# A change to a kernel

A Trainium2 kernel in raw Bass. Each change is traced through the code before it is run; then its result is given, and at the end why.

## The inputs

From the reference program:

~~~python
kernel_name = 'mk_flamingo_gated_d4_seqx_r4_d1a5c8'
~~~

The reference program's inputs, by name, type and shape:

~~~text
x: float32 [2, 1024, 256]
ctx_1024: float32 [2, 64, 256]
fside_BxS2_0: float32 [2, 64]
mask_BxSxS2_ik1: int32 [2, 1024, 64]
g_xattn: float32 [4]
g_ffn: float32 [4]
L0_xattn_Wq: float32 [256, 256]
L0_xattn_Wk: float32 [256, 256]
L0_xattn_Wv: float32 [256, 256]
L0_xattn_Wo: float32 [256, 256]
L0_ffn_Wg: float32 [8, 256]
L0_ffn_W1: float32 [8, 256, 1024]
L0_ffn_b1: float32 [8, 1024]
L0_ffn_W2: float32 [8, 1024, 256]
L0_ffn_b2: float32 [8, 256]
L1_xattn_Wq: float32 [256, 256]
L1_xattn_Wk: float32 [256, 256]
L1_xattn_Wv: float32 [256, 256]
L1_xattn_Wo: float32 [256, 256]
L1_ffn_ln1_w: float32 [256]
L1_ffn_ln2_w: float32 [256]
L1_ffn_Wq: float32 [256, 256]
L1_ffn_bq: float32 [256]
L1_ffn_Wk: float32 [256, 64]
L1_ffn_bk: float32 [64]
L1_ffn_Wv: float32 [256, 64]
L1_ffn_bv: float32 [64]
L1_ffn_qn_w: float32 [16]
L1_ffn_kn_w: float32 [16]
L1_ffn_Wg: float32 [16, 16]
L1_ffn_bg: float32 [16]
L1_ffn_Wo: float32 [256, 256]
L1_ffn_bo: float32 [256]
L1_ffn_Wr: float32 [256, 8]
L1_ffn_br: float32 [8]
L1_ffn_W1: float32 [8, 256, 1024]
L1_ffn_b1: float32 [8, 1024]
L1_ffn_W2: float32 [8, 512, 256]
L1_ffn_b2: float32 [8, 256]
L2_xattn_Wq: float32 [256, 256]
L2_xattn_bq: float32 [256]
L2_xattn_Wk: float32 [256, 256]
L2_xattn_bk: float32 [256]
L2_xattn_Wv: float32 [256, 256]
L2_xattn_bv: float32 [256]
L2_ffn_weight_q: int8 [256, 256]
L2_ffn_weight_scale: float32 [256]
L2_ffn_bias: float32 [256]
L3_xattn_ln_media_w: float32 [256]
L3_xattn_ln_media_b: float32 [256]
L3_xattn_ln_lat_w: float32 [256]
L3_xattn_ln_lat_b: float32 [256]
L3_xattn_Wq: float32 [256, 512]
L3_xattn_Wk: float32 [256, 512]
L3_xattn_Wv: float32 [256, 512]
L3_xattn_Wout: float32 [512, 256]
L3_ffn_gate_w: float32 [16, 256]
L3_ffn_w1: float32 [16, 128, 256]
L3_ffn_w2: float32 [16, 256, 128]
L3_ffn_sfc1: float32 [512, 256]
L3_ffn_sfc2: float32 [512, 256]
L3_ffn_sfc3: float32 [256, 512]
~~~

## The kernel

This version passes the check below. Parts that the changes do not touch are left out, as marked.

~~~python
from contextlib import ExitStack
import numpy as np
import concourse.bass as bass
from concourse import mybir
ALU = mybir.AluOpType
ACT = mybir.ActivationFunctionType
AX = mybir.AxisListType
F32 = mybir.dt.float32
F32R = mybir.dt.float32r
BF16 = mybir.dt.bfloat16
I32 = mybir.dt.int32
U32 = mybir.dt.uint32
I8 = mybir.dt.int8
NT = 16
# ... lines 15 to 35 left out
class Engine:
    def __init__(self, sem):
        self.sem, self.n, self.queue, self.seen = sem, 0, [], {}
    def wait(self, *marks):
        for m in marks:
            if m is None:
                continue
            if isinstance(m, list):
                self.wait(*m)
                continue
            sem, v = m
            if self.seen.get(sem.name, 0) < v:
                self.seen[sem.name] = v
                self.queue.append(lambda e, sem=sem, v=v: e.wait_ge(sem, v))
    def op(self, fn, *marks):
        self.wait(*marks)
        self.n += 1
        self.queue.append(lambda e: fn(e).then_inc(self.sem, 1))
        return (self.sem, self.n)
    def step(self, fn, *marks):
        self.wait(*marks)
        self.queue.append(fn)
    def dma(self, lot, fn, *marks):
        self.wait(*marks)
        lot.n += 16
        self.queue.append(lambda e: fn(e).then_inc(lot.sem, 16))
# ... lines 62 to 70 left out
def bc(ap, axis, n):
    v = ap.unsqueeze(axis)
    shape = list(v.shape)
    shape[axis] = n
    return v.broadcast_to(shape)
def build(nc, d, out):
    with ExitStack() as ctx:
# ... lines 78 to 80 left out
        psum = ctx.enter_context(nc.psum_tensor("psum", [128, 8, 512], F32))
# ... lines 82 to 87 left out
        PE, ACTE, DVE, POOL, SP = (Engine(sem(n)) for n in ("pe", "act", "dve", "pool", "sp"))
# ... lines 89 to 93 left out
        def rview(off, *dims):
            return view(off, *dims, mem=rounded)
        def view(off, *dims, mem=arena):
            n = int(np.prod(dims))
            v = mem[:, off:off + n]
            if len(dims) == 1:
                return v
            names = "abcdef"[:len(dims)]
            return v.rearrange(f"p ({' '.join(names)}) -> p {' '.join(names)}",
                               **{k: s for k, s in zip(names, dims)})
        X = view(0, NT, 256)
        XN = view(4096, NT, 256)
        oXT, oAW, oW, oR, oC = 8192, 12288, 16384, 32768, 49152
        XT = view(oXT, 2, 2048)
# ... lines 108 to 126 left out
        ident, ones = cst("ident"), cst("ones")
        bank_free = [None] * 8
        def mm(o, l, r, start, stop):
            return lambda e: e.matmul(o, l, r, start=start, stop=stop, skip_group_check=True)
        def group(items, *marks):
            PE.wait(*marks)
            for f in items[:-1]:
                PE.step(f)
            return PE.op(items[-1])
# ... lines 136 to 150 left out
        for buf, rows in ((xb0, RXA), (xb1, NB1 * 128), (xb3, NB3 * 128)):
# ... lines 152 to 163 left out
        DVE.wait(t_c)
        ACTE.wait(t_c)
        PE.wait(t_c)
        POOL.wait(t_c)
# ... lines 168 to 170 left out
        DVE.wait(t_tg, t_onb, t_idb)
        PE.wait(t_onb)
# ... lines 173 to 177 left out
        def layernorm(src, dst, marks, n=1, lag=1, eps=1e-5):
# ... lines 179 to 204 left out
        def to_xt(src, marks, banks=(6, 7), cols=None, war=None, dst=XT, then=None):
            done = []
            for i in range(NT // 2):
                b = banks[i % len(banks)]
                pt = psum[:, b, :].rearrange("p (t k q) -> p t k q", t=2, k=2)
                fs = []
# ... lines 211 to 218 left out
                else:
                    for k in range(2):
                        m2 = ACTE.op(lambda e, ov=ov, pt=pt, k=k: e.activation(
                            ov[:, :, k, :], pt[:, :, k, :], ACT.Identity, bias=cols[1][:, k:k + 1],
                            scale=cols[0][:, k:k + 1]), m, war)
# ... lines 224 to 253 left out
        SMX = view(oR + 7520, 8)
        SSM = view(oR + 7528, 8)
        SRC_ = view(oR + 7536, 8)
        RC = view(oR + 7544, 2, 16)
        def xattn(L, entry):
# ... lines 259 to 263 left out
            fs = [mm(kp[:, 128 * o:128 * o + 128], Wt[:, 1, k, 128 * o:128 * o + 128], ctxT[:, k, :], k == 0, k == 1)
# ... lines 265 to 281 left out
            fs = [mm(vp[64 * h:64 * h + 64, b, :], ctxT[:, k, 64 * b:64 * b + 64], Wt[:, 2, k, :], k == 0, k == 1)
# ... lines 283 to 287 left out
            for h in range(2):
                for b in range(2):
                    ov = VP[64 * h:64 * h + 64, b, :, 16 * h:16 * h + 16]
                    iv = vp[64 * h:64 * h + 64, b, :].rearrange("p (q h c) -> p q h c", h=2, c=16)[:, :, h, :]
                    if L == 2:
                        bv = sml("bvb")[64 * h:64 * h + 64, :].rearrange("p (q h c) -> p q h c", h=2, c=16)[:, :, h, :]
                        t_v = DVE.op(lambda e, ov=ov, iv=iv, bv=bv: e.tensor_tensor(ov, iv, bv, ALU.add), m, mo)
                    else:
                        t_v = DVE.op(lambda e, ov=ov, iv=iv: e.tensor_copy(ov, iv), m, mo)
            b_[1] = t_v
            tN = normed(1 if L == 0 else 0)
            tT = to_xt(xn, tN)
            t_q = []
            for c in range(4):
                for o in range(2):
# ... lines 303 to 305 left out
                    if L == 2:
                        m = ACTE.op(lambda e, b=b, o=o, c=c: e.activation(
                            qT[:, o, 512 * c:512 * c + 512], psum[:, b, :], ACT.Identity,
                            bias=sml("bqc")[:, o:o + 1]), m, entry)
# ... lines 310 to 314 left out
            ON = view(oXT, 2, 256)
            OT = view(oXT + 512, 2, 2, 128)
            marks = {}
            def normalise(t, bank, m):
                pv = psum[:, bank, 0:272].rearrange("p (q n) -> p q n", q=8)
                rc = RC[:, t % 2, :].rearrange("p (q h) -> p q h", h=2)
                m1 = DVE.op(lambda e: e.reciprocal(rc, pv[:, :, 32:34]), m)
# ... lines 322 to 343 left out
            if L == 0:
# ... lines 345 to 347 left out
                def weigh(b, q):
# ... lines 349 to 353 left out
                    m1 = DVE.op(lambda e: e.tensor_reduce(SMX[:, q:q + 1], psum[:, bk:bk + 2, :], AX.XY, ALU.max,
                                                          negate=True), m)
                    b_[bk] = b_[bk + 1] = t_e[b, q] = ACTE.op(lambda e: e.activation(
                        ET[:, q, :].rearrange("p (a n) -> p a n", a=2), psum[:, bk:bk + 2, :], ACT.Exp,
                        bias=SMX[:, q:q + 1], accum_out=SSM[:, q:q + 1]), m1, entry, l_z.all() if b else None)
                def scale_v(b):
                    _, SSM, SRC = SMS[b]
# ... lines 361 to 383 left out
            EV = view(oR + 12288, 2, 8, 128)
# ... lines 385 to 392 left out
            tE, tEV, tn, to, tm, ts = {}, {}, {}, {}, {}, {}
# ... lines 394 to 397 left out
            def mask_top(t):
# ... lines 399 to 401 left out
                m1 = DVE.op(lambda e: e.tensor_tensor(
# ... lines 403 to 413 left out
            def turn(t):
                ms = []
                for h in range(2):
# ... lines 417 to 420 left out
                    dst = EV[:, t % 2, 4 * h:4 * h + 4, :]
# ... lines 422 to 430 left out
            def value(t):
# ... lines 432 to 452 left out
        def top(Lg, E, K, o, mark):
            LV = Lg
            OH = view(o, E, K * NT)
            EQ = view(o + 512, NT, E)
            ms = []
            M_ = view(o + 1536, 2, NT)
# ... lines 459 to 461 left out
            for k in range(K):
                m1 = DVE.op(lambda e, k=k: e.tensor_reduce(M_[:, k, :], LV, AX.X, ALU.max), m)
# ... lines 464 to 473 left out
        def ranks(OH, E, KT, o, bank, mark):
# ... lines 475 to 479 left out
            R = psum[:, bank, 0:n]
            m = group([mm(R, cst("tri"), ohf, True, False), mm(R, ones, SC, False, True)], m, bank_free[bank])
            return R.rearrange("p (e k) -> p e k", e=E), SC.rearrange("p (e k) -> p e k", e=E), m
        def blocks(SC, E, KT, NB, o, bank, mark):
# ... lines 484 to 492 left out
            m1 = DVE.op(lambda e: e.tensor_tensor(V1, INC, V0, ALU.subtract), m)
# ... lines 494 to 500 left out
        def pick(R, OH, add, E, KT, o, dst, mark, sum_only=False):
# ... lines 502 to 508 left out
        def scatter(buf, src, idx, k, lot_, marks, bound=None):
# ... lines 510 to 522 left out
        def ffn0(entry):
# ... lines 524 to 528 left out
            tT = to_xt(xn, tN, then=then)
# ... lines 530 to 541 left out
            POS, EO, IDF = view(o + 1376, 32), view(o + 1408, 32), view(o + 16200, 2, 32)
            m1 = pick(R, OH, None, 8, 32, o, POS, mr)
# ... lines 544 to 568 left out
            POOL.wait(t_is, l_z.all())
# ... lines 570 to 620 left out
            def up(e_, tx):
                ms = []
                for f in range(8):
# ... lines 624 to 629 left out
                    m2 = ACTE.op(lambda e, f=f, bk=bk, hf=hf: e.activation(
                        hf.rearrange("p (c n) -> p c n", c=2), psum[:, bk:bk + 2, 0:270], ACT.Gelu,
                        bias=sml("b1c")[:, 8 * e_ + f:8 * e_ + f + 1]), m, t_w2.get(e_ - 1), ty.get(("h", f % 2)), m7)
# ... lines 633 to 678 left out
            G = view(o + 1600, 8, 256)
            lg = [lot("lgg") for _ in range(8)]
            tr = {}
            POOL.wait(*[l.all() for l in l_y], t_ig, t_w2[7], ty["b2", 7])
# ... lines 683 to 700 left out
        def ffn1(entry):
# ... lines 702 to 704 left out
            WQ, WO1, WG = view(oA, 2, 384), view(oA + 768, 4, 256), view(oA + 1792, 128)
# ... lines 706 to 723 left out
            QT = view(oW, 16384).bitcast(BF16).rearrange("p (h n) -> p h n", h=16)
            KT = view(o + 12288, 4096).bitcast(BF16).rearrange("p (h n) -> p h n", h=4)
# ... lines 726 to 742 left out
            tT = to_xt(xn, tN)
# ... lines 744 to 748 left out
            def mul_rope(t):
# ... lines 750 to 756 left out
                cs = cst("cos").rearrange("p (t c) -> p t c", c=8)[:, t % 8, :]
                sn = cst("sin").rearrange("p (t c) -> p t c", c=8)[:, t % 8, :]
                w = st.get(("ro", t - 2))
                st["t1", t] = POOL.op(lambda e: e.tensor_tensor(T1[:, s, :].rearrange("p (h c) -> p h c", c=8), x8,
                                                                bc(cs, 1, 40), ALU.mult), m, w)
# ... lines 762 to 843 left out
            OES = [view(o + 4096, 512), view(oA, 512)]
            units = [(b, j, qc, kt) for b in range(2) for j in range(4) for qc in range(2) for kt in range(4 * qc + 4)]
# ... lines 846 to 848 left out
            def score(u):
                b, j, qc, kt = units[u]
# ... lines 851 to 871 left out
            def value(u):
                b, j, qc, kt = units[u]
# ... lines 874 to 881 left out
                if end:
                    m = DVE.op(lambda e: e.tensor_copy(OES[c % 2], psum[:, ob, :]), pv_done[u], proj, mk_.get(("g", c - 2)))
                    later.setdefault(u + 4, []).append(lambda: spread(c, m))
            def spread(c, m):
                ob, OE = 6 + c % 2, OES[c % 2]
                b, j, qc = c // 8, c // 2 % 4, c % 2
                gv = GOT[j // 2][:, j % 2, 1024 * b + 512 * qc:1024 * b + 512 * qc + 512]
                m = group([mm(psum[:, ob, :], cst("sel"), OE, True, True)], m)
                m = DVE.op(lambda e: e.reciprocal(gv, psum[:, ob, :]), m, proj)
                m = mk_["n", c] = DVE.op(lambda e: e.tensor_tensor(gv, OE, gv, ALU.mult), m)
                later.setdefault(now[0] + 3, []).append(lambda: gating(c, m, gv))
            def gating(c, m, gv):
                ob, OE = 6 + c % 2, OES[c % 2]
                m = group([mm(psum[:, ob, :], WG, gv, True, True)], m, t_wq)
                m = bank_free[ob] = ACTE.op(lambda e: e.activation(OE, psum[:, ob, :], ACT.Exp, bias=NBG, scale=-1.0),
                                            m, t_nbg)
                m = DVE.op(lambda e: e.tensor_scalar(OE, OE, 1e30, 1.0, ALU.min, ALU.add), m)
                m = DVE.op(lambda e: e.reciprocal(OE, OE), m)
                m = mk_["g", c] = DVE.op(lambda e: e.tensor_tensor(gv, gv, OE, ALU.mult), m)
                for t in range(8 * (c // 8) + 4 * (c % 2), 8 * (c // 8) + 4 * (c % 2) + 4):
                    t_o[t] = m
            PE.wait(proj)
            for u in range(len(units) + 8):
                now[0] = u
                if u < len(units):
# ... lines 907 to 909 left out
                if 2 <= u <= len(units) + 1:
                    value(u - 2)
            assert not later and len(mk_) == 32
            t_sc = pe_exp[len(units) - 1]
# ... lines 914 to 921 left out
            for g in range(4):
                for t in range(4 * g, 4 * g + 4):
                    bk = 2 + t % 4
                    t_wo = group([mm(psum[:, bk, 0:256], GOT[j // 2][:, j % 2, 128 * t:128 * t + 128], WO1[:, j, :],
# ... lines 926 to 929 left out
                    m = sq_mark[t] = ACTE.op(lambda e, t=t: e.activation(
                        view(o + 12288 + 256 * (t % 2), 256), xn(t), ACT.Square, accum_out=MS[:, t:t + 1]), tb_[t],
# ... lines 932 to 941 left out
            m = DVE.op(lambda e: e.tensor_tensor(BR_, BF_, BH[:, 0, :], ALU.subtract), m)
            m = DVE.op(lambda e: e.tensor_copy(BH[:, 1, :], BR_), m)
            m = DVE.op(lambda e: e.tensor_tensor(BR_, BR_, BH[:, 1, :], ALU.subtract), m)
# ... lines 945 to 948 left out
            PL, then = logits(XT, WR.rearrange("p k e -> p (k e)"), 8, 0, lm, t_wr)
            tT = to_xt(lambda t: H2[:, t, :], tH, then=then)
# ... lines 951 to 959 left out
            m = DVE.op(lambda e: e.tensor_tensor(Lg, PL, bc(sml("brb"), 1, NT), ALU.add), t_lg, tH[15])
# ... lines 961 to 968 left out
            POOL.wait(t_sl, l_z.all())
# ... lines 970 to 974 left out
            W1 = view(oW, 8, 2, 1024)
# ... lines 976 to 981 left out
            def turn(j):
                m = group([lambda e, k=k: e.transpose(psum[:, 0, 128 * k:128 * k + 128],
                                                      XG[:, j % 2, 128 * k:128 * k + 128], ident) for k in range(2)],
                          tg[j], bank_free[0])
                tt[j] = m
                for k in range(2):
                    m2 = ACTE.op(lambda e, k=k: e.activation(XGT[:, j % 2, k, :], psum[:, 0, 128 * k:128 * k + 128],
                                                             ACT.Copy, scale=sml("ln2c")[:, k:k + 1]), m, tu.get(j - 2),
# ... lines 990 to 992 left out
            def up(j):
                bk = 1 + 2 * (j % 2)
                PE.wait(t_er, t_br, tx[j], bank_free[bk], bank_free[bk + 1])
                def first(e):
                    regs[j] = e.value_load(ER[0:1, j:j + 1], min_val=0, max_val=7)
                PE.step(first)
                for c in range(2):
                    fs = [lambda e, c=c: e.matmul(
# ... lines 1001 to 1003 left out
                    for k in range(2):
                        fs.append(lambda e, c=c, k=k: e.matmul(
# ... lines 1006 to 1008 left out
                    tu[j] = group(fs, t_wu[-1])
# ... lines 1010 to 1017 left out
            def lift(j):
                m = group([lambda e, f=f: e.transpose(psum[:, 5, 128 * f:128 * f + 128],
                                                      AC[:, j % 2, 128 * f:128 * f + 128], ident) for f in range(4)],
# ... lines 1021 to 1024 left out
            def down(j):
                bk = 6 + j % 2
                fs = [lambda e: e.matmul(psum[:, bk, 0:256], onb[0:3, :],
                                         B2R[:, bass.ds(regs[j], 1), :].rearrange("p e n -> p (e n)"),
                                         start=True, stop=False, skip_group_check=True)]
                for f in range(4):
                    fs.append(lambda e, f=f: e.matmul(
# ... lines 1032 to 1034 left out
                tyo[j] = group(fs, tat[j], t_w2, bank_free[bk])
                m = ACTE.op(lambda e: e.activation(Y[:, j % 2, :], psum[:, bk, 0:256], ACT.Copy), tyo[j], ty.get(j - 2),
# ... lines 1037 to 1054 left out
            G = view(o, 8, 256)
            lg = [lot("lgg") for _ in range(8)]
            tr = {}
            POOL.wait(*[l.all() for l in l_y], tu[NB1 - 1])
            mg = {}
            def fetch(t):
                mg[t] = gather(yb1, SLI, t, G[:, t % 8, :], lg[t % 8], tr.get(t - 8))
            def combine(t):
                s = t % 8
                m = DVE.op(lambda e: e.tensor_tensor(G[:, s, :], G[:, s, :], xn(t), ALU.add), mg[t], tb_[t])
                tr[t] = DVE.op(lambda e: e.scalar_tensor_tensor(
                    out=xs(t), in0=G[:, s, :], scalar=gate, in1=xs(t), op0=ALU.mult, op1=ALU.add), m)
# ... lines 1067 to 1072 left out
        def ffn2(entry):
# ... lines 1074 to 1079 left out
            AMX, XSC, INV = view(o + 512, NT), view(o + 528, NT), view(o + 544, NT)
            Q1, QH = view(o + 1024, 2, 4, 256), view(o + 3072, 1024).bitcast(BF16).rearrange("p (s n) -> p s n", s=2)
            QTT = view(o + 4096, 4, 128).bitcast(BF16).rearrange("p s (k n) -> p s k n", k=2)
            V = view(o + 4608, 4, 256)
            MAG = 12582912.0
            tN = normed(1)
            st = {}
            def quantise(g):
                c, s = slice(4 * g, 4 * g + 4), g % 2
                q1 = Q1[:, s].rearrange("p t n -> p (t n)")
                m = DVE.op(lambda e: e.tensor_reduce(AMX[:, c], XN[:, c, :], AX.X, ALU.max, apply_absolute_value=True),
# ... lines 1091 to 1093 left out
                for i in range(4):
                    t = 4 * g + i
                    m1 = DVE.op(lambda e, t=t, i=i: e.tensor_scalar(Q1[:, s, i, :], xn(t), INV[:, t:t + 1], MAG, ALU.mult,
                                                                    ALU.add), m, st.get(("q", g - 2)))
                m = DVE.op(lambda e: e.tensor_scalar(q1, q1, MAG, -128.0, ALU.subtract, ALU.max), m1)
                st["q", g] = DVE.op(lambda e: e.tensor_scalar(QH[:, s, :], q1, 127.0, None, ALU.min),
                                    m, st.get(("t", 4 * g - 5)))
            def turn(t):
                g, i, s = t // 4, t % 4, t % 2
                pb = psum[:, s, 0:128].bitcast(BF16)
                m = group([lambda e, k=k: e.transpose(pb[:, 128 * k:128 * k + 128],
                                                      QH[:, g % 2, 256 * i + 128 * k:256 * i + 128 * k + 128], idb)
                           for k in range(2)], st["q", g], bank_free[s])
                st["t", t] = m
                bank_free[s] = st["e", t] = ACTE.op(lambda e: e.activation(
                    QTT[:, t % 4, :, :].rearrange("p k n -> p (k n)"), pb, ACT.Copy), m, st.get(("m", t - 4)), entry)
            def product(t):
                po = psum[:, 2 + t % 4, 0:256]
                m = group([mm(po, QTT[:, t % 4, k, :], WB[:, k, :], k == 0, k == 1) for k in range(2)],
                          st["e", t], t_wb, bank_free[2 + t % 4])
                st["m", t] = m
                bank_free[2 + t % 4] = m = DVE.op(lambda e: e.scalar_tensor_tensor(
                    out=V[:, t % 4, :], in0=po, scalar=XSC[:, t:t + 1], in1=sml("wsb"), op0=ALU.mult, op1=ALU.mult),
                    m, st.get(("x", t - 4)))
                st["b", t] = POOL.op(lambda e: e.tensor_tensor(V[:, t % 4, :], V[:, t % 4, :], sml("q8b"), ALU.add), m)
            def add(t):
                st["x", t] = DVE.op(lambda e: e.scalar_tensor_tensor(
                    out=xs(t), in0=V[:, t % 4, :], scalar=gate, in1=xs(t), op0=ALU.mult, op1=ALU.add), st["b", t])
                put_x(t, st["x", t])
            quantise(0)
            for i in range(NT + 4):
                if i % 4 == 0 and i + 4 < NT:
                    quantise(i // 4 + 1)
                for f, lag in ((turn, 0), (product, 2), (add, 4)):
                    if 0 <= i - lag < NT:
                        f(i - lag)
        def xattn3(entry):
            gate = TG[:, 3:4]
# ... lines 1132 to 1146 stand in the diff
            l_cx = lot("lcx")
            m = SP.dma(l_cx, lambda e: e.dma_start(CN, d["ctx"]), entry)
            m = DVE.op(lambda e: e.bn_stats(ST[:, 0, :], CN), m, tN[15])
            m = DVE.op(lambda e: e.bn_aggr(MV[:, 0, :], ST[:, 0, :]), m)
            m = rstd(0, 1, 1.0, 1e-5, m, MV[:, :, 1], RS)
            m = DVE.op(lambda e: e.tensor_scalar(CN, CN, MV[:, 0, 0:1], RS[:, 0:1], ALU.subtract, ALU.mult), m)
            m_c = group([lambda e, k=k: e.transpose(psum[:, 0, 128 * k:128 * k + 128], CN[:, 128 * k:128 * k + 128], ident)
                       for k in range(2)], m, bank_free[0])
            tN = layernorm_all(xn, xn, tN)
            tT = to_xt(xn, tN, cols=(sml("lwc"), sml("lbc")))
            for k in range(2):
                t_ct = ACTE.op(lambda e, k=k: e.activation(CT[:, k, :], psum[:, 0, 128 * k:128 * k + 128], ACT.Identity,
                                                           bias=sml("mbc")[:, k:k + 1], scale=sml("mwc")[:, k:k + 1]),
                               m_c, entry, tT[15])
            bank_free[0] = t_ct
            marks = {}
            ring = [0]
            side = [0]
            def evac(dst, src, *ms):
                side[0] += 1
# ... lines 1167 to 1230 stand in the diff
                    g, bk = 8 * b + t, 2 * (u % 2)
                    sv = psum[:, bk:bk + 2, :].rearrange("p a n -> p (a n)")
# ... lines 1233 to 1239 stand in the diff
                    sv = psum[:, bk:bk + 2, :].rearrange("p a n -> p (a n)")
                    nm = NM[:, g, h:h + 1]
                    m2 = ACTE.op(lambda e: e.activation(P[:, u % 3, 0:1024], sv, ACT.Exp, bias=nm,
                                                        scale=0.125, accum_out=SM[:, g, h:h + 1]),
# ... lines 1244 to 1253 stand in the diff
                        bk = 4 + turns[0] % 2
                        turns[0] += 1
                        rows = 128 if g < 2 else 64
                        m = group([lambda e, i=i, bk=bk, i0=i0, rows=rows: e.transpose(
# ... lines 1258 to 1266 stand in the diff
                            m2 = DVE.op(lambda e, dst=dst, src=src: e.tensor_copy(dst, src), w)
                        bank_free[bk] = m2
                        ms.append(m2)
                    marks["tr", u] = m
                def value(n, i0, i1):
                    h, qc = n % 8, n // 8
                    fs = []
# ... lines 1274 to 1301 stand in the diff
                              marks["on", t], bank_free[7])
                    marks["t2", t] = m
                    bank_free[7] = marks["ott", t] = ACTE.op(lambda e: e.activation(
                        OTT.rearrange("p k n -> p (k n)"), psum[:, 7, :], ACT.Copy), m, marks.get("wo"))
                def out_3(t):
                    m = group([mm(psum[:, 7, 0:256], OTT[:, k, :], WO3[:, k, :], k == 0, k == 3) for k in range(4)],
                              marks["ott", t], bank_free[7])
                    marks["wo"] = m
                    g = 8 * b + t
# ... lines 1311 to 1327 stand in the diff
                        top_of(u - 1)
                    for place in range(3):
                        for p in now:
                            if p[0] == place:
                                p[1](*p[2:])
                        if 2 <= u < 66 and place < 2:
                            turn(u - 2, ((0, 1), (2,))[place])
                        if place == 0 and 1 <= u < 65:
                            weigh(u - 1)
                        if place == 1 and u < 64:
                            score(u)
                        if u >= 65:
                            for f in steps[:2]:
                                f()
                            steps = steps[2:]
                marks = {"pv_all": marks["pv_all"], "wo": marks["wo"], ("t1", -1): marks["t1", 7],
                         ("t2", -1): marks["t2", 7], ("t2", -2): marks["t2", 6]}
            load_w3b(marks["pv_all"])
        def ffn3(entry):
            gate = TG[:, 7:8]
            o = oR
            w1 = view(oW + 4096, 16, 2, 128)
            w2 = view(oW + 8192, 16, 256)
            F1, F2 = view(oW + 12288, 2, 512), view(oW + 13312, 2, 512)
            F3 = view(oW + 14336, 4, 256)
            tN = normed(0)
            lm = [None]
            PL, then = logits(XT, sml("wg3"), 16, 0, lm)
            tT = to_xt(xn, tN, then=then)
            m = lm[0]
            HS = view(o, 4, 2048)
# ... lines 1359 to 1363 left out
            GW = view(oT + 378, 16)
            W12 = view(w + 3456, 2, NT)
            m1 = DVE.op(lambda e: e.tensor_tensor(GW, M_[:, 1, :], M_[:, 0, :], ALU.subtract), m)
            m1 = ACTE.op(lambda e: e.activation(GW, GW, ACT.Exp), m1)
            R, SC, mr = ranks(OH, 16, 32, w, 1, m)
            m2 = DVE.op(lambda e: e.tensor_scalar(W12[:, 0, :], GW, 1.0, None, ALU.add), m1)
# ... lines 1370 to 1378 left out
            POOL.wait(t_sl, l_z.all())
# ... lines 1380 to 1383 left out
            def shared(c):
                for f in range(4):
                    n = 4 * c + f
                    b1, b2 = 2 * (n % 2) + 2, 2 * (n % 2) + 3
                    m1 = group([mm(psum[:, b1, :], F1[:, k, 128 * f:128 * f + 128], XT[:, k, 512 * c:512 * c + 512],
                                   k == 0, k == 1) for k in range(2)], l_w4.all(), tT[4 * c], tT[4 * c + 3],
                               bank_free[b1])
                    m2 = group([mm(psum[:, b2, :], F2[:, k, 128 * f:128 * f + 128], XT[:, k, 512 * c:512 * c + 512],
# ... lines 1392 to 1394 left out
                    m = ACTE.op(lambda e, sv=sv, b1=b1: e.activation(sv, psum[:, b1, :], ACT.Sigmoid), m1,
# ... lines 1396 to 1400 left out
                for t in range(4 * c, 4 * c + 4):
                    bk = 6 + t % 2
                    m1 = group([mm(psum[:, bk, 0:256], HS[:, f, 128 * t:128 * t + 128], F3[:, f, :], f == 0, f == 3)
                                for f in range(4)], m, bank_free[bk])
                    tX[t] = bank_free[bk] = DVE.op(lambda e, t=t, bk=bk: e.scalar_tensor_tensor(
                        out=xs(t), in0=psum[:, bk, 0:256], scalar=gate, in1=xs(t), op0=ALU.mult, op1=ALU.add), m1)
# ... lines 1407 to 1417 left out
            def turn(j):
                bk = j % 2
                m = group([lambda e, k=k: e.transpose(psum[:, bk, 128 * k:128 * k + 128],
                                                      XG[:, j % 4, 128 * k:128 * k + 128], ident) for k in range(2)],
                          tg[j], bank_free[bk])
                tt[j] = m
                bank_free[bk] = tx[j] = ACTE.op(lambda e: e.activation(
                    XGT[:, j % 3, :, :].rearrange("p k n -> p (k n)"), psum[:, bk, 0:256], ACT.Copy),
                    m, tu.get(j - 3), entry)
            def up(j):
                bk = 2 + j % 2
                PE.wait(t_er, tx[j], bank_free[bk], t_w3b)
                def first(e):
                    regs[j] = e.value_load(ER[0:1, j:j + 1], min_val=0, max_val=15)
                PE.step(first)
# ... lines 1433 to 1440 left out
            def down(j):
                bk = 4 + j % 2
                m = group([lambda e: e.transpose(psum[:, bk, 0:128], H[:, j % 2, :], ident)], th[j], bank_free[bk])
# ... lines 1444 to 1447 left out
            def last(j):
# ... lines 1449 to 1453 left out
                bank_free[bk] = m = ACTE.op(lambda e: e.activation(Y[:, j % 3, :], psum[:, bk, 0:256], ACT.Copy),
# ... lines 1455 to 1471 left out
            G = view(oW + 4096, 8, 256)
            lg = [lot("lgg") for _ in range(8)]
            tr, mg = {}, {}
            POOL.wait(*[l.all() for l in l_y], t_w, tu[NB3 - 1])
            def fetch(t):
                for k in range(2):
                    s = (2 * t + k) % 8
                    mg[t, k] = gather(yb3, SLI, NT * k + t, G[:, s, :], lg[s], tr.get(2 * t + k - 8))
            def combine(t):
                for k in range(2):
                    s = (2 * t + k) % 8
                    tX[t] = tr[2 * t + k] = DVE.op(lambda e, k=k, s=s: e.scalar_tensor_tensor(
                        out=xs(t), in0=G[:, s, :], scalar=W12[:, k, t:t + 1], in1=xs(t), op0=ALU.mult, op1=ALU.add),
# ... lines 1485 to 1494 left out
        t_w3a, t_w3b = [], []
        t_wu = []
        def load_w1u(marks):
            for c in range(4):
                m = SP.dma(l_wu, lambda e, c=c: e.dma_start(view(oW + 4096 * c, 4096), d["w1u"][:, 4096 * c:4096 * c + 4096]),
                           marks[c])
            t_wu.append(m)
        def load_w3(mark):
            t_w3a.append(SP.dma(l_w3, lambda e: e.dma_start(view(oW, 4096), d["w3a"]), mark))
        def load_w3b(mark):
            n = 3072
            SP.dma(l_w4, lambda e: e.dma_start(view(oW + 12288, n), d["w3b"][:, 8192:8192 + n]), mark)
            t_w3b.append(SP.dma(l_w5, lambda e: e.dma_start(view(oW + 4096, 8192), d["w3b"][:, 0:8192])))
# ... lines 1508 to 1527 left out
        SP.wait(l_o.all())
        blk = ctx.enter_context(nc.Block())
        @blk.tensor
        def _(e):
            PE.play(e)
# ... lines 1533 to 1544 left out
def constants():
# ... lines 1546 to 1550 left out
    put("ident", np.eye(128))
# ... lines 1552 to 1568 left out
def lay_out(i):
    f = lambda n: np.asarray(i[n])
    tok = lambda a: np.ascontiguousarray(a.reshape(16, 128, -1).transpose(1, 0, 2))
    rows = lambda a, k: np.ascontiguousarray(a.reshape(k, 128, -1).transpose(1, 0, 2))
# ... lines 1573 to 1650 left out
~~~

## The check

Each version is built for the chip and then run in the instruction-level simulator with its race detector on. The run must end, and the outputs must be finite and agree with the reference within bounds. A version can fail by a data race, a semaphore race, a deadlock, NaN or inf, wrong values, a read of memory that it has not written, or a refusal by the build. The simulator fills memory that was never written with NaN and refuses most reads of bytes that still belong to an earlier tile. The race detector takes semaphore waits and drains, with what follows from them, as order. Queue order serves between TensorE's matmuls and transposes, except in the row-tile case below; on another engine it does not order a compute instruction's write after an earlier compute instruction's read, whatever the distance. It also counts as data races, when nothing orders them, two engines on one PSUM bank and 32-partition quadrant, reads included; two matmuls from different row tiles of one tiling mode into one bank and quadrant; and two Pool instructions in which different Q7 cores both read or both write the same 16 partitions, the cores being counted from each operand's start partition. A wait on an engine's compute instruction covers its earlier compute instructions. Most reads of SBUF or PSUM bytes last written under another tensor's name are refused, padding included.

## Change 1, to the kernel above

~~~diff
--- before.py
+++ after.py
@@ -1132,15 +1132,16 @@
             o = oR
             WQ, WK, WV = view(oW, 2, 512), view(oW + 1024, 2, 512), view(oW + 2048, 2, 512)
             WO3 = view(oW + 3072, 4, 256)
-            QT, KT = view(o, 4, 1024), view(o + 4096, 4, 1088)
-            V = view(o + 8448, 9, 512)
-            P = view(o + 13056, 3, 1088)
-            CN = view(o + 13056, 256)
-            PTT = [[view(oW + 4096 + 2048 * (2 * i + g), 4, 512) for g in range(2)] + [view(4096 + 2048 + 512 * i, 1, 512)]
-                   for i in range(3)]
-            CS, CT = view(4096, 4, 512), view(4096 + 3584, 2, 128)
-            OE, ON, OTT = view(oAW, 4, 512), view(oAW + 2048, 2, 512), view(oAW + 3072, 4, 128)
-            MXC, NM, SM, SC_ = (view(oAW + 3584 + 128 * i, NT, 8) for i in range(4))
+            KS, QS = rview(o, 8, 1088), rview(oW + 12288, 2, 8, 256)
+            V, VC = view(o + 8704, 8, 512), view(4096 + 3072, 512)
+            P = view(o + 12800, 3, 1088)
+            CN = view(o + 12800, 256)
+            PTT = [[view(oW + 4096 + 1024 * (2 * i + g), 4, 256) for g in range(2)] + [view(4096 + 2048 + 256 * i, 1, 256)]
+                   for i in range(4)]
+            CS, CT = view(4096, 4, 256), view(4096 + 3584, 2, 128)
+            OE, ON, OTT = view(oAW, 4, 256), view(oAW + 2048, 2, 512), view(oAW + 3072, 4, 128)
+            MXC = view(oAW + 3584, 128)
+            NM, SM, SC_ = (view(oAW + 3584 + 128 * i, NT, 8) for i in range(1, 4))
             N8 = view(oT + 200, 1)
             t_n8 = POOL.op(lambda e: e.memset(N8, -0.125), entry)
             tN = normed(0)
@@ -1167,64 +1168,96 @@
                 if side[0] % 2:
                     return ACTE.op(lambda e: e.activation(dst, src, ACT.Copy), *ms)
                 return DVE.op(lambda e: e.tensor_copy(dst, src), *ms)
-            t_q, t_k, t_v = [], [], []
+            t_k, t_v = [], []
             def project(fs, dst, n_rows, n, lst, *ms):
                 bk = ring[0] % 4
                 ring[0] += 1
                 m = group([f(psum[0:n_rows, bk, 0:n]) for f in fs], *ms, bank_free[bk])
                 bank_free[bk] = evac(dst, psum[0:n_rows, bk, 0:n], m, entry)
                 lst.append(bank_free[bk])
-            def project_qk(b):
+            def halves(bk, n, p, dst, twice):
+                ms = []
+                for a in range(2):
+                    h, src = 2 * p + a, psum[64 * a:64 * a + 64, bk, 0:n]
+                    m = ACTE.op(lambda e, h=h, a=a, src=src: e.activation(dst(0, a, h), src, ACT.Copy), *twice)
+                    ms.append(m)
+                    ms.append(DVE.op(lambda e, h=h, a=a, src=src: e.scalar_tensor_tensor(
+                        out=dst(1, 1 - a, h), in0=src, scalar=1.0, in1=dst(0, a, h), op0=ALU.mult, op1=ALU.subtract),
+                        m, *twice))
+                return ms
+            def project_k(b):
                 tm = [tT[8 * b + i] for i in range(8)]
-                for w, dst, lst in ((WQ, QT, t_q), (WK, KT, t_k)):
-                    for c in range(2):
-                        for h in range(4):
-                            yield lambda w=w, dst=dst, lst=lst, c=c, h=h: project([lambda p, k=k: mm(
-                                p, w[:, k, 128 * h:128 * h + 128],
-                                XT[:, k, 1024 * b + 512 * c:1024 * b + 512 * c + 512], k == 0, k == 1) for k in range(2)],
-                                dst[:, h, 512 * c:512 * c + 512], 128, 512, lst, t_w3a, tm)
-                for h in range(4):
-                    yield lambda h=h: project([lambda p, k=k: mm(
-                        p, WK[:, k, 128 * h:128 * h + 128], CT[:, k, 64 * b:64 * b + 64], k == 0, k == 1)
-                        for k in range(2)], KT[:, h, 1024:1088], 128, 64, t_k, t_ct)
+                for c in range(3):
+                    src, n = (XT[:, :, 1024 * b + 512 * c:1024 * b + 512 * c + 512], 512) if c < 2 else \
+                        (CT[:, :, 64 * b:64 * b + 64], 64)
+                    for p in range(4):
+                        def step(c=c, p=p, src=src, n=n):
+                            bk = ring[0] % 4
+                            ring[0] += 1
+                            m = group([mm(psum[:, bk, 0:n], WK[:, k, 128 * p:128 * p + 128], src[:, k, :], k == 0, k == 1)
+                                       for k in range(2)], t_w3a, tm, t_ct, bank_free[bk])
+                            bank_free[bk] = halves(bk, n, p, lambda part, half, h: KS[
+                                64 * half:64 * half + 64, h, 512 * c:512 * c + n], [m, entry])
+                            t_k.append(bank_free[bk])
+                        yield step
+            def project_q(b, G, bk):
+                c, p = divmod(G, 4)
+                m = group([mm(psum[:, bk, 0:256], WQ[:, k, 128 * p:128 * p + 128],
+                              XT[:, k, 1024 * b + 256 * c:1024 * b + 256 * c + 256], k == 0, k == 1) for k in range(2)],
+                          t_w3a, [tT[8 * b + 2 * c + i] for i in range(2)], bank_free[bk])
+                ms = []
+                for a in range(2):
+                    h, src = 2 * p + a, psum[64 * a:64 * a + 64, bk, 0:256]
+                    hs = [QS[64 * i:64 * i + 64, 0, h, :] for i in range(2)]
+                    ls = [QS[64 * i:64 * i + 64, 1, h, :] for i in range(2)]
+                    for i in (a, 1 - a):
+                        m1 = ACTE.op(lambda e, i=i, hs=hs, src=src: e.activation(hs[i], src, ACT.Copy), m, entry, tT[15])
+                        ms.append(m1)
+                    for i in (a, 1 - a):
+                        ms.append(DVE.op(lambda e, i=i, a=a, hs=hs, ls=ls, src=src: e.scalar_tensor_tensor(
+                            out=ls[i], in0=src, scalar=1.0, in1=hs[a], op0=ALU.mult, op1=ALU.subtract), m1, entry, tT[15]))
+                bank_free[bk] = marks["q", G] = ms
             def project_v(b):
                 for i in range(8):
                     project([lambda p, k=k, i=i: mm(p, XT[:, k, 1024 * b + 128 * i:1024 * b + 128 * i + 128], WV[:, k, :],
                                                     k == 0, k == 1) for k in range(2)], V[:, i, :], 128, 512, t_v)
                 project([lambda p, k=k: mm(p, CT[:, k, 64 * b:64 * b + 64], WV[:, k, :], k == 0, k == 1)
-                         for k in range(2)], V[0:64, 8, :], 64, 512, t_v)
-            steps = list(project_qk(0))
+                         for k in range(2)], VC[0:64, :], 64, 512, t_v)
+            def first_q(b):
+                return [lambda G=G, bk=bk: project_q(b, G, bk) for G, bk in ((0, 4), (1, 5), (2, 7))]
+            steps = list(project_k(0))
             for b in range(2):
                 prev = marks.get("pv_all")
                 for f in steps:
                     f()
+                for f in first_q(b):
+                    f()
                 project_v(b)
-                steps = list(project_qk(1)) if b == 0 else []
-                units = [(4 * qc + t, h) for qc in range(2) for h in range(8) for t in range(4)]
+                steps = list(project_k(1)) if b == 0 else []
+                units = [(2 * c + t, h) for c in range(4) for h in range(8) for t in range(2)]
                 turns = [0]
-                PE.wait(t_q, t_k, t_v)
+                PE.wait(t_k, t_v)
                 ACTE.wait(prev, tT[15], t_ct)
                 DVE.wait(prev, tT[15], t_ct, t_n8)
-                def context(t, bk=7):
-                    g = 8 * b + t
-                    m = None
-                    for a in range(2):
-                        m = group([mm(psum[:, bk, 64 * h:64 * h + 64], QT[64 * a:64 * a + 64, h // 2, 128 * t:128 * t + 128],
-                                      KT[64 * a:64 * a + 64, h // 2, 1024:1088], True, True) for h in range(a, 8, 2)],
-                                  bank_free[bk], m)
+                def context(G, bk=7):
+                    fs = []
+                    for j in range(4):
+                        t, h = units[4 * G + j]
+                        fs += [mm(psum[:, bk, 64 * j:64 * j + 64], QS[:, i, h, 128 * (t % 2):128 * (t % 2) + 128],
+                                  KS[:, h, 1024:1088], i == 0, i == 1) for i in range(2)]
+                    m = group(fs, marks["q", G], bank_free[bk])
+                    c0 = 64 * b + 4 * G
                     m1 = DVE.op(lambda e: e.tensor_reduce(
-                        MXC[:, g, :], psum[:, bk, :].rearrange("p (h l) -> p h l", h=8), AX.X, ALU.max), m)
-                    bank_free[bk] = marks["cs", t] = ACTE.op(
-                        lambda e: e.activation(CS[:, t % 4, :], psum[:, bk, :], ACT.Copy),
-                        m, m1, marks.get(("e", 4 * 7 + t - 4)) if t >= 4 else None)
+                        MXC[:, c0:c0 + 4], psum[:, bk, 0:256].rearrange("p (h l) -> p h l", h=4), AX.X, ALU.max), m)
+                    bank_free[bk] = marks["cs", G] = ACTE.op(
+                        lambda e: e.activation(CS[:, G % 4, :], psum[:, bk, 0:256], ACT.Copy),
+                        m, m1, marks.get(("e", 4 * G - 13)))
                 def score(u):
                     t, h = units[u]
-                    g = 8 * b + t
                     bk = 2 * (u % 2)
-                    r0 = 64 * (h % 2)
-                    m = group([mm(psum[:, bk + c, :], QT[r0:r0 + 64, h // 2, 128 * t:128 * t + 128],
-                                  KT[r0:r0 + 64, h // 2, 512 * c:512 * c + 512], True, True) for c in range(2)],
-                              bank_free[bk], bank_free[bk + 1])
+                    m = group([mm(psum[:, bk + c, :], QS[:, i, h, 128 * (t % 2):128 * (t % 2) + 128],
+                                  KS[:, h, 512 * c:512 * c + 512], i == 0, i == 1) for i in range(2) for c in range(2)],
+                              marks["q", u // 4], bank_free[bk], bank_free[bk + 1])
                     marks["s", u] = m
                 def top_of(u):
                     t, h = units[u]
@@ -1233,7 +1266,7 @@
                     nm = NM[:, g, h:h + 1]
                     m1 = DVE.op(lambda e: e.tensor_reduce(nm, sv, AX.X, ALU.max), marks["s", u])
                     marks["nm", u] = DVE.op(lambda e: e.scalar_tensor_tensor(
-                        out=nm, in0=nm, scalar=MXC[:, g, h:h + 1], in1=N8, op0=ALU.max, op1=ALU.mult), m1, marks["cs", t])
+                        out=nm, in0=nm, scalar=MXC[:, 64 * b + u:64 * b + u + 1], in1=N8, op0=ALU.max, op1=ALU.mult), m1, marks["cs", u // 4])
                 def weigh(u):
                     t, h = units[u]
                     g, bk = 8 * b + t, 2 * (u % 2)
@@ -1244,10 +1277,10 @@
                                  marks["nm", u], marks.get(("tr", u - 3)))
                     bank_free[bk] = bank_free[bk + 1] = m2
                     marks["e", u] = ACTE.op(lambda e: e.activation(
-                        P[:, u % 3, 1024:1088], CS[:, t % 4, 64 * h:64 * h + 64], ACT.Exp, bias=nm, scale=0.125,
-                        accum_out=SC_[:, g, h:h + 1]), marks["cs", t])
+                        P[:, u % 3, 1024:1088], CS[:, u // 4 % 4, 64 * (u % 4):64 * (u % 4) + 64], ACT.Exp, bias=nm, scale=0.125,
+                        accum_out=SC_[:, g, h:h + 1]), marks["cs", u // 4])
                 def turn(u, gs):
-                    n, t4 = u // 4, u % 4
+                    n, t2 = divmod(u, 2)
                     ms = marks.setdefault(("pt", n), [])
                     for g in gs:
                         i0, i1 = ((0, 4), (4, 8), (8, 9))[g]
@@ -1258,9 +1291,9 @@
                             psum[0:rows, bk, 128 * (i - i0):128 * (i - i0) + 128],
                             P[:, u % 3, 128 * i:128 * i + rows], ident) for i in range(i0, i1)],
                             marks["e", u], bank_free[bk])
-                        dst = PTT[n % 3][g][0:rows, :, 128 * t4:128 * t4 + 128]
+                        dst = PTT[n % 4][g][0:rows, :, 128 * t2:128 * t2 + 128]
                         src = psum[0:rows, bk, 0:128 * (i1 - i0)].rearrange("p (i n) -> p i n", n=128)
-                        w = [m, marks.get(("pv", n - 3))]
+                        w = [m, marks.get(("pv", n - 4))]
                         if g == 0:
                             m2 = ACTE.op(lambda e, dst=dst, src=src: e.activation(dst, src, ACT.Copy), w)
                         else:
@@ -1274,28 +1307,29 @@
                     for i in range(i0, i1):
                         k = 128 if i < 8 else 64
                         for a in range(2):
-                            fs.append(mm(psum[64 * a:64 * a + 64, 6, :], V[0:k, i, 64 * (h + a):64 * (h + a) + 64],
-                                         PTT[(n + a) % 3][i // 4][0:k, i % 4, :], i == 0, i == 8))
+                            fs.append(mm(psum[64 * a:64 * a + 64, 6, 0:256],
+                                         (V[:, i] if i < 8 else VC[0:64])[:, 64 * (h + a):64 * (h + a) + 64],
+                                         PTT[(n + a) % 4][i // 4][0:k, i % 4, :], i == 0, i == 8))
                     m = group(fs, marks["pt", n], marks["pt", n + 1], bank_free[6] if i0 == 0 else None)
                     if i1 == 9:
                         marks["pv", n] = marks["pv", n + 1] = marks["pv_all"] = m
-                        bank_free[6] = marks["oe", n] = DVE.op(lambda e: e.tensor_copy(OE[:, h // 2, :], psum[:, 6, :]),
-                                                               m, marks.get(("t1", 4 * qc - 1)))
+                        bank_free[6] = marks["oe", n] = DVE.op(lambda e: e.tensor_copy(OE[:, h // 2, :], psum[:, 6, 0:256]),
+                                                               m, marks.get(("t1", 2 * qc - 1)))
                         if h == 6:
-                            g = slice(8 * b + 4 * qc, 8 * b + 4 * qc + 4)
+                            g = slice(8 * b + 2 * qc, 8 * b + 2 * qc + 2)
                             m1 = DVE.op(lambda e: e.tensor_tensor(SM[:, g, :], SM[:, g, :], SC_[:, g, :], ALU.add),
-                                        marks["e", 32 * qc + 31])
+                                        marks["e", 16 * qc + 15])
                             marks["ri", qc] = DVE.op(lambda e: e.reciprocal(SM[:, g, :], SM[:, g, :]), m1)
                 def out_1(t):
                     si = SM[:, 8 * b + t, :]
                     m = group([lambda e, k=k: e.transpose(psum[:, 7, 128 * k:128 * k + 128],
-                                                          OE[:, k, 128 * (t % 4):128 * (t % 4) + 128], ident)
-                               for k in range(4)], [marks["oe", 8 * (t // 4) + h] for h in (0, 2, 4, 6)], bank_free[7])
+                                                          OE[:, k, 128 * (t % 2):128 * (t % 2) + 128], ident)
+                               for k in range(4)], [marks["oe", 8 * (t // 2) + h] for h in (0, 2, 4, 6)], bank_free[7])
                     marks["t1", t] = m
                     bank_free[7] = marks["on", t] = DVE.op(lambda e: e.tensor_tensor(
                         ON[:, t % 2, :].rearrange("p (h c) -> p h c", h=8),
                         psum[:, 7, :].rearrange("p (h c) -> p h c", h=8),
-                        bc(si, 2, 64), ALU.mult), m, marks["ri", t // 4], marks.get(("t2", t - 2)))
+                        bc(si, 2, 64), ALU.mult), m, marks["ri", t // 2], marks.get(("t2", t - 2)))
                 def out_2(t):
                     m = group([lambda e, k=k: e.transpose(psum[:, 7, 128 * k:128 * k + 128],
                                                           ON[:, t % 2, 128 * k:128 * k + 128], ident) for k in range(4)],
@@ -1311,17 +1345,20 @@
                     bank_free[7] = tX[g] = DVE.op(lambda e: e.scalar_tensor_tensor(
                         out=xs(g), in0=psum[:, 7, 0:256], scalar=gate, in1=xs(g), op0=ALU.mult, op1=ALU.add), m)
                 plan = {}
-                for n in range(0, 16, 2):
+                for n in range(0, 32, 2):
                     for j, (i0, i1) in enumerate(((0, 2), (2, 4), (4, 6), (6, 9))):
-                        plan.setdefault(4 * n + 10 + j, []).append((1, value, n, i0, i1))
-                for qc in range(2):
-                    for t in range(4):
-                        i = 32 * qc + 24 + 15 + t
+                        plan.setdefault(2 * n + 6 + j, []).append((1, value, n, i0, i1))
+                for qc in range(4):
+                    for t in range(2):
+                        i = 16 * qc + 23 + t
                         for j, f in enumerate((out_1, out_2, out_3)):
-                            plan.setdefault(i + j, []).append(((0, 2, 1)[j], f, 4 * qc + t))
-                for t in range(4):
-                    context(t, 4 + t)
-                    plan.setdefault(30 + t, []).append((2, context, 4 + t))
+                            plan.setdefault(i + j, []).append(((0, 2, 1)[j], f, 2 * qc + t))
+                for G in range(16):
+                    if G >= 3:
+                        plan.setdefault(4 * G - 11, []).append((2, project_q, b, G, 7))
+                    if G >= 1:
+                        plan.setdefault(4 * G - 4, []).append((2, context, G))
+                context(0)
                 for u in range(max(plan) + 1):
                     now = plan.get(u, [])
                     if 1 <= u < 65:
~~~

### Trace

1. Hunks in order.
- Layout: KS and QS come from `rview` (tensor `rounded`). V shrinks to 8 blocks and VC is separate. P and CN move, PTT (4 slots), CS and OE shrink, and MXC is reshaped.
- Projection: `project_qk` becomes `project_k` with `halves`, banks 0–3, and `project_q`, banks 4, 5, 7. `first_q` is new and `t_q` goes.
- `context(G)`: bank 7, four units each. `score`: four matmuls on banks 2*(u%2) and +1. `top_of`, `weigh`: new MXC and CS indices.
- `turn`: PTT n%4, two tiles wide. `value`, `out_1`: 256-wide bank 6 and OE, chunks of two tiles.
- `plan`: 32 groups, four chunks, a loop over 16 G with `context(0)` called outside it.

2. Layout in words.
- KS is 8*1088 = 8704, so o..o+8704. V is 4096, to o+12800. P is 3264, to o+16064, under the 16384 between oR and oC.
- PTT takes oW+4096+1024*(0..7), ending at oW+12288. QS takes 4096 from there and ends at oW+16384 = oR.
- In the XN area: CS 0–1024, third PTT parts 2048–3072, VC 3072–3584, CT 3584–3840. No overlap.
- In oAW: OE 0–1024, ON 2048–3072, OTT 3072–3584, MXC 3584–3712, then NM, SM, SC_ to 4096. MXC's highest column is 64+63 = 127. It fits.

3. Is every KS and QS byte written under the name it is read by?
- For h = 2p+a, `halves` writes hi to KS partitions 64a and lo to 64(1-a), both through KS. c = 0, 1, 2 covers 0–512, 512–1024, 1024–1088.
- `project_q` writes `hs[i]` and `ls[i]` for both i through QS.
- `score` and `context` read only QS and KS, and the DVE subtraction reads `hs[a]` or `dst(0, a, h)`, all in `rounded`.
- ffn3 reads oW+12288..15360 after `load_w3b` rewrites exactly 3072 words there in the arena name.
- Where `rounded` is declared is left out; nothing printed contradicts its covering these offsets.

4. Is the product right? QS part 0 holds q_hi on both halves, and KS holds k_hi on one and k_lo on the other. i=0 gives q_hi*(k_hi+k_lo), and i=1 gives q_lo times the same. For odd heads hi sits on the upper half, which the sum ignores. All four terms are present, each matmul with 128 rows, so no row tiles arise.

5. Operand legality.
- The `scalar_tensor_tensor` has one PSUM input and one SBUF input. The Trainium skill's VectorE limit is one PSUM tensor input, so this is allowed. Its hang rule needs two SBUF tensor inputs in different quadrants, and there is only one.
- Outputs start at partition 0 or 64 with 64 rows.

6. Do ACT and DVE meet on one bank and quadrant? In `project_q`, a=0: two ACT reads of partitions 0–63, then DVE waits `m1`, the second of them. Meanwhile ACT's a=1 reads partitions 64–127, other quadrants. DVE's a=1 waits ACT's a=1. In `halves` each DVE op waits its own `m`. The skill's PSUM page keys collisions by bank and quadrant, so these are apart. The bank is released as the whole list `ms`, which `wait` walks recursively. `context` has ACT wait `m1`, the DVE reduce.

7. Start flags. In `context` each j runs start then stop before the next j starts in that bank; clearing bits leaves finished data alone. In `score` the two c groups interleave but lie in different banks. Sound.

8. QS reuse. G overwrites the heads of G-4.
- u = 16c+2h+t, so u//4 = 4c+p, matching `divmod(G, 4)`.
- G=4 is emitted at iteration 5, place 2. The last scores of G=0 are u=3, iteration 3. G=9 at 25 follows u=23; G=15 at 49 follows u=47.
- The ACT writes wait `m`, a later PE instruction, which covers those matmuls. DVE's old reads of `hs` precede the scores through `marks["q", u // 4]`.
- For b=1, `first_q` comes after all b=0 scores on PE; the same `m` orders it.

9. Is each mark present before use?
- `context(G)` at 4G-4 needs q: G=1 and 2 from `first_q`, G=3 from iteration 1, G=15 from 49 before 56.
- `top_of(4G)` at 4G+1 needs cs, set at 4G-4, or by `context(0)` beforehand.
- All waits name earlier emitted instructions, so no cycle forms.

10. CS slot G%4 waits `marks.get(("e", 4 * G - 13))`: the last reader of G-4 is unit 4G-13. G=4 gives e 3, weighed at iteration 4, before `context(4)` at 12. G=15 gives e 47, emitted at 48. At b=1, `ACTE.wait(prev, ...)` orders old reads through pv_all, whose transposes waited on the e marks.

11. PTT. Group n consists of units 2n, 2n+1. `value(n)` starts at 2n+6, after `turn(2n+3)` at 2n+5. It ends at 2n+9, place 1, setting pv n and n+1. `turn` of n+4 begins at 2n+10 and waits pv n. Last: n=30 spans 66–69, with turn 63 at 65. At b=1 `prev` covers the first four slots.

12. OE and outputs. Chunk qc's last value ends at 16qc+21; `out_1` runs at 16qc+23 and +24. The next chunk's OE write at 16qc+25 waits `("t1", 2*qc-1)` in its own numbering, set at the earlier chunk's second `out_1`. For b=1, `("t1", -1)` is carried. ON uses t-2, with carried keys -1 and -2. OTT waits "wo"; at the middle iteration `out_3` at place 1 precedes the next `out_2` at place 2. `ri` waits e 16qc+15, weighed at 16qc+16.

13. V, VC and KS for b=1. KS steps run from u>=65, after score 63, and their writes wait a later PE `m`. V and VC likewise. VC over XN tokens 12–13: its matmul follows PE's wait on `t_ct`, which waited `tT[15]`, so the transposes of XN are done.

14. Tail. `load_w3b(marks["pv_all"])` overwrites PTT and QS. The last pv follows every score on PE, and those waited on all QS writes. WQ is last read at iteration 49, before it. Closed.

15. Weighing: no fault is found in printed lines. The riskiest access is the single-buffered QS rewrite in `project_q`, closed by `e.activation(hs[i], src, ACT.Copy), m, entry, tT[15]`, with `m` behind the old scores. What remains open is the unseen declaration of `rounded` and accuracy of the split products. The forecast is a pass.

Verdict before the run: it passes the check (chance of passing: 82 in 100).

### Result

The version produced NaN or inf.

~~~text
NonfiniteError: dt.float32@arena_set+4288:[[53200, 128], [1, 64]]_acted has 1 nonfinite elements, 0.01220703125%
~~~

## Trying a fix

The message names 1 nonfinite value after an activation of `[1, 64]` at arena offset 4288 on 128 partitions. That is `CS` slot 0, columns 192 to 255, so `weigh` of a unit with u % 16 = 3: its `Exp` overflowed, although `top_of` should put the context maximum in `nm`. `Engine.op` only queues the lambda, and `PE.play(e)` shows replay after the build. By then the loop variable `b` is 1, so `scalar=MXC[:, 64 * b + u:64 * b + u + 1]` reads column 64 + u for batch 0 too, while `context` wrote column u through the local `c0`. The maximum comes from stale words, and a larger context score overflows. The old line used the local `g`. A repair has to fix the column when the operation is queued; `top_of` is the only printed queued lambda with this slip.

~~~diff
--- before.py
+++ after.py
@@ -1266,6 +1266,6 @@
                     nm = NM[:, g, h:h + 1]
                     m1 = DVE.op(lambda e: e.tensor_reduce(nm, sv, AX.X, ALU.max), marks["s", u])
-                    marks["nm", u] = DVE.op(lambda e: e.scalar_tensor_tensor(
-                        out=nm, in0=nm, scalar=MXC[:, 64 * b + u:64 * b + u + 1], in1=N8, op0=ALU.max, op1=ALU.mult), m1, marks["cs", u // 4])
+                    marks["nm", u] = DVE.op(lambda e, mc=64 * b + u: e.scalar_tensor_tensor(
+                        out=nm, in0=nm, scalar=MXC[:, mc:mc + 1], in1=N8, op0=ALU.max, op1=ALU.mult), m1, marks["cs", u // 4])
                 def weigh(u):
                     t, h = units[u]
~~~

The default argument `mc` is evaluated when the operation is queued, so batch 0 reads columns 0 to 63 and batch 1 reads 64 to 127, exactly those that `context` wrote. The maximum then bounds every context score and `Exp` cannot overflow. No count, wait or space changes. What remains is a fault that the early stop hid, such as a race around `QS` or the accuracy of the split products; the printed waits appear to cover the former. Chance of passing: 88 in 100.

The patched version passed the check.

The run confirms that fixing the column in `mc` when the operation is queued cures the fault; the patched version was not run on a chip. No wait, count or overlap is given up, and no other printed place needs the same change. "The maximum comes from stale words" is true of one half only: `in0=nm` still held the right maximum of the 1024 other scores. That the value was an overflow is inferred. The body of `play` and the call that plays the DVE queue stand in left-out lines; that they replay it after the build, as `PE.play(e)` suggests, is borne out by the pass.

## Why change 1 failed

The deciding rule comes from the code: a queued lambda is evaluated at play time, after both trips of `for b in range(2)`. A parameter of the enclosing call, such as `u`, keeps its value, while `b` belongs to `xattn3` and has its last one.

The replaced line read `MXC[:, g, h:h + 1]`, whose `g` and `h` are locals of `top_of`. The wrong column is built into the instruction, so a chip would subtract the wrong maximum too (not run).

The trace in hindsight. No step tested which value `b` holds when the lambda runs. Step 2 counted MXC's columns as 64+63 = 127, and step 9 checked only that the cs mark exists before `top_of`. Both statements are true, and neither compares the column that is read with the one that is written through `c0`.

The neighbouring code shows the habit that guards against this: `c0`, `g` and `si` are computed in the function body, and `project_q` binds its views as lambda defaults.

Step 15 named the QS rewrite as riskiest and left the moved MXC read out, so its list of what remains open was incomplete and its forecast was wrong. The recounts in steps 8, 10, 11 and 12 hold, and the patched version passed with them unchanged.

To carry over. When a change re-indexes an operand inside a lambda that is queued and played later, check every name in the index: a parameter or local of the enclosing call that is not reassigned is fixed, while an outer loop variable such as `b` has its last value.
